# A change to a kernel

A Trainium2 kernel in raw Bass. Each change is traced through the code before it is run; then its result is given, and at the end why.

## The inputs

The reference program's inputs, by name, type and shape:

~~~text
L0_attn_x: float32 [4, 1024, 256]
L0_attn_W_in: float32 [1024, 256]
L0_attn_conv_w: float32 [512, 1, 4]
L0_attn_conv_b: float32 [512]
L0_attn_W_x: float32 [96, 512]
L0_attn_W_dt: float32 [512, 64]
L0_attn_b_dt: float32 [512]
L0_attn_A_log: float32 [512, 16]
L0_attn_W_out: float32 [256, 512]
L0_ffn_w1: float32 [1024, 256]
L0_ffn_b1: float32 [1024]
L0_ffn_w2: float32 [256, 1024]
L0_ffn_b2: float32 [256]
L1_attn_Wq: float32 [256, 256]
L1_attn_Wk: float32 [256, 256]
L1_attn_Wv: float32 [256, 256]
L1_attn_Wo: float32 [256, 256]
L1_attn_bo: float32 [256]
L1_ffn_router_W: float32 [256, 15]
L1_ffn_router_b: float32 [15]
L1_ffn_sW1: float32 [256, 256]
L1_ffn_sb1: float32 [256]
L1_ffn_sW2: float32 [256, 256]
L1_ffn_sb2: float32 [256]
L1_ffn_eW1: float32 [15, 256, 256]
L1_ffn_eb1: float32 [15, 256]
L1_ffn_eW2: float32 [15, 256, 256]
L1_ffn_eb2: float32 [15, 256]
~~~

## The kernel

This version passes the check below. Parts that the changes do not touch are left out, as marked.

~~~python
import numpy as np
import concourse.bass as bass
from concourse import mybir
from contextlib import ExitStack
FP32 = mybir.dt.float32
BF16 = mybir.dt.bfloat16
FP32R = mybir.dt.float32r
ALU = mybir.AluOpType
ACT = mybir.ActivationFunctionType
AX = mybir.AxisListType
NB = 4
SEQ = 1024
TOK = NB * SEQ
D = 256
CH = 512
# ... lines 16 to 20 left out
    def __init__(self, sb, p, res=None, nrm=None):
# ... lines 22 to 46 left out
def ln_moments(nc, dve, ln, lns, step, count, mean_scale=0.5):
    dve.wait_ge(lns.steps, count[0])
    step(nc.vector.tensor_tensor(ln.mean[:, :], ln.stats[:, :, 1], ln.stats[:, :, 4], ALU.add))
    step(nc.vector.tensor_tensor(ln.diff[:, :], ln.stats[:, :, 1], ln.stats[:, :, 4], ALU.subtract))
    step(nc.vector.tensor_tensor(ln.var[:, :], ln.stats[:, :, 2], ln.stats[:, :, 5], ALU.add))
    dve.wait_ge(lns.steps, count[0])
    step(nc.vector.tensor_tensor(ln.diff[:, :], ln.diff[:, :], ln.diff[:, :], ALU.mult))
    step(nc.vector.tensor_scalar(ln.var[:, :], ln.var[:, :], 1.0 / D, EPS, ALU.mult, ALU.add))
    step(nc.vector.tensor_scalar(ln.mean[:, :], ln.mean[:, :], mean_scale, None, ALU.mult))
    dve.wait_ge(lns.steps, count[0])
    step(nc.vector.scalar_tensor_tensor(ln.var[:, :], ln.diff[:, :], 0.25, ln.var[:, :], ALU.mult, ALU.add))
# ... lines 58 to 73 left out
def ln_pe(nc, pe, ln, lns, P, bank, ident, c):
    pe.wait_ge(lns.done, (c + 2) * 4)
    for k in range(2):
        for t in range(4):
            last = nc.tensor.transpose(P[:, bank + k, t * 128:(t + 1) * 128], ln.nrm[:, t, k * 128:(k + 1) * 128],
                                       ident[:, :])
    last.then_inc(lns.turned, 1)
def ln_act(nc, act, ln, lns, P, bank, XN, XT, c):
    act.wait_ge(lns.done, (c + 2) * 4)
    nc.scalar.copy(XN[:, bass.ds(c * 4, 4), :], ln.nrm[:, :, :])
    act.wait_ge(lns.turned, c + 1)
    nc.scalar.copy(XT[:, :, bass.ds(c * CH, CH)], P[:, bank:bank + 2, :]).then_inc(lns.stored, 1)
def mamba_phase(nc, XN, P, ident, x_tok, x_feat, w_in, conv_w, conv_b, w_x, w_dt, b_dt, a_log, w_out, bc_scratch):
    ctx = ExitStack()
    with ctx:
        def sb(name, shape, dt=FP32):
            return ctx.enter_context(nc.sbuf_tensor(name, shape, dt))
# ... lines 91 to 179 left out
        def _(sync):
# ... lines 181 to 204 left out
            for dst, src in ((conv_b_sb[:, :], conv_b), (w_x_sb[:, :, :], w_x), (w_dt_sb[:, :], w_dt),
                             (b_dt_sb[:, :], b_dt), (a_exp[:, :, :], a_log)):
                sync.dma_start(dst, src).then_inc(small_loaded, 16)
            for dst, src in ((w_in_sb[:, :, 512:1024], w_in[:, :, 512:1024]), (w_out_sb[:, :, :], w_out)):
                sync.dma_start(dst, src).then_inc(late_loaded, 16)
# ... lines 210 to 336 left out
        def _(act):
# ... lines 338 to 342 left out
            def keep_xs(c, pair):
# ... lines 344 to 348 left out
                bank = xs_bank(c, 2 * pair)
                nc.scalar.copy(xs[:, 2 * pair:2 * pair + 2, 3:CH + 3], P[:, bank:bank + 2, :]).then_inc(xs_ready, 1)
# ... lines 351 to 354 left out
            def keep_xdbl(c):
                act.wait_ge(xdbl_ready, c + 1)
                nc.scalar.copy(low[:, :], P[0:64, xdbl_bank(c), :]).then_inc(low_ready, 1)
                if not none_before(c):
                    act.wait_ge(scratch_written, c * 16)
                nc.scalar.copy(bc_own[64:96, :], P[64:96, xdbl_bank(c), :]).then_inc(bc_own_ready, 1)
# ... lines 361 to 398 left out
            def normalise(c):
                act.wait_ge(shift_ready, c + 1)
                nc.scalar.copy(spare[:, 0:1], ident[:, 0:1])
# ... lines 402 to 500 left out
        def _(dve):
# ... lines 502 to 519 left out
            def finish_delta(c, par, m):
                dve.wait_ge(sp_step, c * 4 + (4 if m else 3))
                nc.vector.scalar_tensor_tensor(delta[par][:, m, :], z[par][:, m, :], 0.0, sp[:, m, :],
                                               ALU.max, ALU.add).then_inc(delta_ready, 1)
            def scan(c, b, half, dt, q, r):
# ... lines 525 to 538 left out
                nc.vector.tensor_tensor_scan(out, P[:, r, :], dbu[:, r, :], initial,
                                             ALU.mult, ALU.add).then_inc(h_ready, 1)
# ... lines 541 to 565 left out
            def add_residual(c, pair):
# ... lines 567 to 570 left out
                nc.vector.tensor_tensor(here, P[:, SIDE + pair, :].rearrange("p (t d) -> p t d", d=D), here,
                                        ALU.add).then_inc(res_added, 1)
# ... lines 573 to 608 left out
def ffn_phase(nc, XN, XT, P, ident, w1, b1, w2, b2_all):
    MT = 8
    ctx = ExitStack()
    with ctx:
        def sb(name, shape, dt=FP32):
            return ctx.enter_context(nc.sbuf_tensor(name, shape, dt))
# ... lines 615 to 659 left out
        def _(sync):
# ... lines 661 to 669 left out
            for dst, src in ((b1_sb, b1), (b2_sb, b2_all.partition_broadcast(128))):
                sync.dma_start(dst[:, :], src).then_inc(w2_loaded, 16)
# ... lines 672 to 675 left out
        def _(pe):
            def up(c, par, first=False):
                pe.wait_ge(x_lo_ready, c + 1)
                for m in range(MT):
                    if not (first and m < 4):
# ... lines 681 to 687 left out
            def down(c, par, first):
                if first:
# ... lines 690 to 713 left out
            def step(c, par, first=False, last=False, more=True):
# ... lines 715 to 718 left out
                down(c, par, first)
                if not first:
# ... lines 721 to 736 left out
            step(0, 0, first=True)
# ... lines 738 to 745 left out
        def _(act):
            def x_high(c, par):
# ... lines 748 to 750 left out
                nc.scalar.copy(spare[:, 0:1], ident[:, 0:1])
                nc.scalar.copy(XT[:, :, bass.ds(c * CH, CH)], P[:, TURN:TURN + 2, :]).then_inc(x_kept, 1)
                act.wait_ge(x_kept, c + 1)
                nc.scalar.copy(spare[:, 1:2], ident[:, 0:1])
                nc.scalar.copy(x_hi[par][:, :, :], XT[:, :, bass.ds(c * CH, CH)]).then_inc(x_hi_ready, 1)
            def gelus(c, par, fresh=False):
                for m in range(MT):
# ... lines 758 to 768 left out
                    nc.scalar.copy(h_hi[par][:, m, :], h[:, m % 4, :]).then_inc(h_hi_ready, 1)
            def step(c, par, first=False, last=False, turn=True, more=True):
                if not last:
                    gelus(c + 1, 1 - par, first)
# ... lines 773 to 786 left out
            step(0, 0, first=True, turn=False)
# ... lines 788 to 805 left out
                                            ALU.subtract).then_inc(h_lo_ready, 1)
            def step(c, par, last=False, turn=True, more=True):
                if not last:
                    lows(c + 1, 1 - par)
                if turn:
                    ln_pool(nc, pool, ln, lns, c - 1)
                if more:
                    x_low(c + 2, par)
            x_low(0, 0)
            x_low(1, 1)
            pool.wait_ge(lns.half, 1)
            lows(0, 0)
            step(0, 0, turn=False)
            step(1, 1)
            with nc.gpsimd.Fori(1, NCH // 2 - 1) as j:
                step(j * 2, 0)
                step(j * 2 + 1, 1)
            step(NCH - 2, 0, more=False)
            step(NCH - 1, 1, last=True, more=False)
            ln_pool(nc, pool, ln, lns, NCH - 1)
        @block.vector
        def _(dve):
            ln_start(nc, ln, lns)
            nc.vector.memset(ones[:, :], 1.0).then_inc(ones_ready, 1)
            dve.wait_ge(w1_loaded, 16)
            nc.vector.scalar_tensor_tensor(w1_abs, w1_sb[:, :, :], -1.0, w1_sb[:, :, :], ALU.mult, ALU.max).then_inc(abs_ready, 1)
            dve.wait_ge(w2_loaded, 48)
            nc.vector.scalar_tensor_tensor(w2_abs[:, :, :], w2_sb[:, :, :], -1.0, w2_sb[:, :, :], ALU.mult, ALU.max).then_inc(abs_ready, 1)
            dve.wait_ge(means_summed, 1)
            nc.vector.tensor_scalar(alpha1[:, :], P[:, DOWN + 1, 0:2 * MT].rearrange("p (m two) -> p m two", two=2)[:, :, 0],
                                    1.0 / D, None, ALU.mult).then_inc(alpha1_ready, 1)
            dve.wait_ge(alpha2_ready, 1)
            with nc.vector.Fori(0, NCH) as c:
                dve.wait_ge(down_ready, c + 1)
                dve.wait_ge(lns.done, (c + 1) * 4)
                nc.vector.tensor_tensor(ln.res[:, :, :], two_banks(P, DOWN), over_tiles(alpha2),
                                        ALU.mult).then_inc(res_step, 1)
                dve.wait_ge(res_step, c * 3 + 1)
                nc.vector.tensor_tensor(ln.res[:, :, :], ln.res[:, :, :], over_tiles(b2_sb), ALU.add).then_inc(res_step, 1)
                dve.wait_ge(res_step, c * 3 + 2)
                nc.vector.tensor_tensor(ln.res[:, :, :], ln.res[:, :, :], XN[:, bass.ds(c * 4, 4), :],
                                        ALU.add).then_inc(res_step, 1)
                dve.wait_ge(res_step, c * 3 + 3)
                ln_dve(nc, dve, ln, lns, c)
def attn_phase(nc, XN, XT, P, ident, wqk, wv, wo, bo, masks):
    HD = 16
    QT = SEQ // 128
    ROWS = 6 * HD
    SLOTS_Q = (0, 0, 0, 1, 1, 2)
    SLOTS_K = (0, 1, 2, 0, 1, 0)
# ... lines 856 to 861 stand in the diff
    GLOBAL = (True, False, True, False)
    NQ = NB * 4
    MAX_GLOBAL = [(i, 0, min((i + 1) * 128, CH)) for i in range(4)]
    for i in range(4, QT):
        MAX_GLOBAL += [(i, 0, CH), (i, CH, (i + 1) * 128 - CH)]
    MAX_COUNT = [4 * (len(MAX_GLOBAL) if g else QT // 2) for g in GLOBAL]
    EXP_GLOBAL = [[(0, 0, 0)], [(1, 0, 0), (3, 0, 384)], [(2, 0, 0), (6, 1, 256)], [(0, 1, 0)], [(1, 1, 0)],
                  [(2, 1, 0)], [(3, 1, 0)], [(4, 1, 0)], [(5, 1, 0), (7, 1, 384)]]
    STEPS = [len(EXP_GLOBAL) if g else QT // 2 for g in GLOBAL]
    TICKS = sum(STEPS)
    FIRST = [sum(STEPS[:p]) for p in range(4)]
    SEQUENCE = [(p, n) for p in range(4) for n in range(STEPS[p])]
    LAST = NB * TICKS
    def queries(j, chunk):
        first = max(j * 128, chunk * CH)
        return first, (chunk + 1) * CH - first
    def max_base(Q):
        return (Q // 4) * sum(MAX_COUNT) + sum(MAX_COUNT[:Q % 4])
    MAX_AT = {}
    for first, offset, each, ticks in ((2, 2, 6, 8), (11, 3, 4, 4), (15, 4, 6, 8), (24, 5, 4, 4)):
        for k in range(ticks):
            MAX_AT[first + k] = (offset, each * k, each)
    def maxima_at(b, l):
        if l in (0, 1):
            offset, first, each = MAX_AT[26 + l]
            Q = 4 * (b - 1) + offset
        elif l in MAX_AT:
            offset, first, each = MAX_AT[l]
            Q = 4 * b + offset
        else:
            return 0, []
        return Q, list(range(first, first + each)) if 0 <= Q < NQ else []
    TURN_AT = {2: 1, 10: 2, 15: 3, 23: 4}
    QK_AT = {3: (3, 0), 4: (3, 1), 7: (4, 0), 8: (4, 1), 15: (5, 0), 16: (5, 1), 20: (6, 0), 21: (6, 1)}
    OUT_AT = {6: 0, 9: 1, 10: 2, 11: 3}
    V_AT = {12: 0, 13: 1, 14: 2, 17: 3}
    FLIP_AT = {18: (0, 0), 19: (0, 1), 22: (1, 0), 24: (1, 1)}
    STATS_AT = {10: 0, 13: 1}
    NORMALISE_AT = {12: 0, 15: 1}
    MEAN_SENT_AT = {2: 1, 10: 2, 15: 3, 23: 4}
    SEND_AT = {6: 3, 10: 4, 18: 5, 23: 6}
    FILL_AT = {8: 3, 12: 4, 21: 5, 25: 6}
    def turn_at(b, l):
        Q = 4 * b + TURN_AT.get(l, -NQ * 2)
        return Q if 0 <= Q < NQ else None
    def qk_at(b, l):
        offset, half = QK_AT.get(l, (-NQ * 2, 0))
        return (4 * b + offset, half) if 0 <= 4 * b + offset < NQ else None
    def out_at(b, l):
        return (b - 1, OUT_AT[l]) if l in OUT_AT and 0 <= b - 1 < NB else None
    def v_at(b, l):
        return (b + 1, V_AT[l]) if l in V_AT and 0 <= b + 1 < NB else None
    def flip_at(b, l):
        return (b - 1, FLIP_AT[l]) if l in FLIP_AT and 0 <= b - 1 < NB else None
    def chunk_at(table, b, l):
        return (b - 1) * 2 + table[l] if l in table and 0 <= b - 1 < NB else None
    def quad_at(table, b, l):
        Q = 4 * b + table.get(l, -NQ * 2)
        return Q if 0 <= Q < NQ else None
    def step_at(T):
        return (T // TICKS,) + SEQUENCE[T % TICKS] if 0 <= T < LAST else None
    def ended_at(T):
        if 0 <= T < LAST:
            b, p, n = step_at(T)
            if n == STEPS[p] - 1:
                return 4 * b + p
        return None
    ALL_TICKS = [(b, l) for b in range(-1, NB + 1) for l in range(TICKS)]
    SIDE_JOB = {}
    for b, l in ALL_TICKS:
        for kind, what in (("turn", turn_at(b, l)), ("qk", qk_at(b, l)), ("out", out_at(b, l)), ("v", v_at(b, l)),
                           ("flip", flip_at(b, l))):
            if what is not None:
                SIDE_JOB[kind, what] = len(SIDE_JOB)
    ctx = ExitStack()
    with ctx:
        def sb(name, shape, dt=FP32):
            return ctx.enter_context(nc.sbuf_tensor(name, shape, dt))
        def sem(name):
            return ctx.enter_context(nc.semaphore(name))
        wqk_sb = sb("a_wqk_sb", [128, 2, 4 * 128])
        wv_sb = sb("a_wv_sb", [128, 2, D])
        wo_sb = sb("a_wo_sb", [128, 4, D])
        bo_sb = sb("a_bo_sb", [128, D])
# ... lines 946 to 951 stand in the diff
        qs = [sb(f"a_qs{i}", [128, 4, SEQ], BF16) for i in range(RING)]
        ks = [sb(f"a_ks{i}", [128, 4, SEQ], BF16) for i in range(RING)]
        vpad = [sb(f"a_vpad{i}", [128, QT, 16, HD + 1]) for i in range(2)]
        pT = [sb(f"a_pT{i}", [128, 4, CH]) for i in range(2)]
        mx = [sb(f"a_mx{i}", [128, 16, QT]) for i in range(2)]
        mx2 = [sb(f"a_mx2{i}", [128, 4, 4, 2]) for i in range(2)]
        spare = sb("a_spare", [128, 4])
        mrest = sb("a_mrest", [32, 128])
        mparts = sb("a_mparts", [32, 3, 128], BF16)
        oT = [sb(f"a_oT{i}", [128, SEQ]) for i in range(KEPT)]
        mask_in = pT[0][:, :, :].rearrange("p h n -> p (h n)")[:, 0:5 * 192].rearrange("p (m n) -> p m n", n=192)
        den_pack = sb("a_den_pack", [128, SEQ // 32])
        den = sb("a_den", [128, SEQ])
        shift = sb("a_shift", [128, 4])
        ln = LnTiles(sb, "a", XN, XN)
        scratch = nc.dram_tensor("a_scratch", [2, 128, 3, SEQ], BF16, kind="Internal").ap()
        inverses = nc.dram_tensor("a_inverses", [128, SEQ // 32], FP32, kind="Internal").ap()
        loaded = sem("a_loaded")
        const_dve = sem("a_const_dve")
        const_pool = sem("a_const_pool")
        mask_ready = sem("a_mask_ready")
        side_ready = sem("a_side_ready")
        side_free = sem("a_side_free")
        hi_ready = sem("a_hi_ready")
        rest_ready = sem("a_rest_ready")
        mid_ready = sem("a_mid_ready")
        lo_ready = sem("a_lo_ready")
        parts_out = sem("a_parts_out")
        stacked = [sem(f"a_stacked{i}") for i in range(RING)]
        stacked_keys = [sem(f"a_stacked_keys{i}") for i in range(RING)]
        s1_ready = sem("a_s1_ready")
        max_done = sem("a_max_done")
        mx_ready = sem("a_mx_ready")
        mhi_ready = sem("a_mhi_ready")
        mrest_ready = sem("a_mrest_ready")
        mmid_ready = sem("a_mmid_ready")
        mlo_ready = sem("a_mlo_ready")
        m_stacked = sem("a_m_stacked")
        v_ready = sem("a_v_ready")
        s2_ready = sem("a_s2_ready")
        p_ready = sem("a_p_ready")
        pv_done = sem("a_pv_done")
        sum_ready = sem("a_sum_ready")
        acc_kept = sem("a_acc_kept")
        den_packed = sem("a_den_packed")
        inv_ready = sem("a_inv_ready")
        inv_sent = sem("a_inv_sent")
        den_spread = sem("a_den_spread")
        o_ready = sem("a_o_ready")
        bo_added = sem("a_bo_added")
        res_added = sem("a_res_added")
        shift_ready = sem("a_shift_ready")
        lns = LnSems(sem, "a")
        SIDE, ACC, MAXIMA = 3, 4, 6
        block = ctx.enter_context(nc.Block())
        @block.sync
        def _(sync):
            sync.wait_ge(const_pool, 1)
            for dst, src in ((wqk_sb[:, :, :], wqk), (wv_sb[:, :, :], wv), (mask_in, masks), (wo_sb[:, :, :], wo),
                             (bo_sb[:, :], bo.partition_broadcast(128))):
                sync.dma_start(dst, src).then_inc(loaded, 16)
            def send_parts(Q):
                sync.wait_ge(lo_ready, Q * 2 + 2)
                if Q >= 2:
                    sync.wait_ge(stacked[(Q - 2) % RING], ((Q - 2) // RING + 1) * STACK_LOADS)
                    sync.wait_ge(stacked_keys[(Q - 2) % RING], ((Q - 2) // RING + 1) * STACK_LOADS)
                sync.dma_start(scratch[Q % 2], parts[:, :, :]).then_inc(parts_out, 16)
            def fill_stacks(Q):
                sync.wait_ge(parts_out, (Q + 1) * PARTS_SENT)
                if Q >= RING:
                    b, p = divmod(Q - RING, 4)
                    sync.wait_ge(s2_ready, 4 * (b * TICKS + FIRST[p] + STEPS[p]))
                for slot in range(6):
                    rows = slice(slot * HD, (slot + 1) * HD)
                    src = scratch[Q % 2, 0:64, SLOTS_Q[slot], :].rearrange("(h d) t -> d h t", d=HD)
                    sync.dma_start(qs[Q % RING][rows, :, :], src).then_inc(stacked[Q % RING], 16)
            def stack_maxima(Q):
                sync.wait_ge(mlo_ready, Q + 1)
                for p in range(3):
                    sync.dma_start(qs[Q % RING][ROWS + p:ROWS + p + 1, :, :], mparts[:, p, :]).then_inc(m_stacked, 16)
            def spread_inverses(Q):
                sync.wait_ge(inv_sent, (Q + 1) * 16)
                if Q:
                    sync.wait_ge(o_ready, Q)
                for h in range(4):
                    src = inverses[32 * h:32 * h + 32, :].rearrange("p n -> (p n)").partition_broadcast(HD)
                    sync.dma_start(den[32 * h:32 * h + HD, :], src).then_inc(den_spread, 16)
            for b, l in ALL_TICKS:
                if ended_at(b * TICKS + l - 4) is not None:
                    spread_inverses(ended_at(b * TICKS + l - 4))
                if quad_at(MEAN_SENT_AT, b, l) is not None:
                    stack_maxima(quad_at(MEAN_SENT_AT, b, l))
                if quad_at(SEND_AT, b, l) is not None:
                    send_parts(quad_at(SEND_AT, b, l))
                if quad_at(FILL_AT, b, l) is not None:
                    fill_stacks(quad_at(FILL_AT, b, l))
        @block.tensor
        def _(pe):
# ... lines 1050 to 1056 stand in the diff
            def turn_maxima(Q):
                side_bank(SIDE_JOB["turn", Q])
                pe.wait_ge(mx_ready, Q + 1)
                nc.tensor.transpose(P[:, SIDE, 0:128], mx[Q % 2][:, :, :].rearrange("p h i -> p (h i)"),
                                    ident[:, :]).then_inc(side_ready, 1)
            def project_qk(Q, half):
                side_bank(SIDE_JOB["qk", (Q, half)])
                b, i = Q // 4, ORDER[Q % 4]
                here = b * SEQ + half * CH
                for k in range(2):
                    last = nc.tensor.matmul(P[:, SIDE, :], wqk_sb[:, k, i * 128:(i + 1) * 128],
                                            XT[:, k, here:here + CH], start=(k == 0), stop=(k == 1))
                last.then_inc(side_ready, 1)
            def project_out(b, j):
                side_bank(SIDE_JOB["out", (b, j)])
                if j == 0:
                    pe.wait_ge(o_ready, (b + 1) * 4)
                for t in (2 * j, 2 * j + 1):
                    for p in range(4):
                        last = nc.tensor.matmul(P[:, SIDE, (t % 2) * D:(t % 2) * D + D],
                                                oT[(4 * b + p) % KEPT][:, t * 128:(t + 1) * 128], wo_sb[:, ORDER[p], :],
                                                start=(p == 0), stop=(p == 3))
                last.then_inc(side_ready, 1)
            def project_v(b, j):
                side_bank(SIDE_JOB["v", (b, j)])
                for t in (2 * j, 2 * j + 1):
                    here = b * SEQ + t * 128
                    for k in range(2):
                        last = nc.tensor.matmul(P[:, SIDE, (t % 2) * D:(t % 2) * D + D], XT[:, k, here:here + 128],
                                                wv_sb[:, k, :], start=(k == 0), stop=(k == 1))
                last.then_inc(side_ready, 1)
            def flip(b, half, k):
                side_bank(SIDE_JOB["flip", (b, (half, k))])
                if k == 0:
                    pe.wait_ge(lns.done, (b * 2 + half + 1) * 4)
                for t in range(4):
                    last = nc.tensor.transpose(P[:, SIDE, t * 128:(t + 1) * 128],
                                               XN[:, b * QT + half * 4 + t, k * 128:(k + 1) * 128], ident[:, :])
                last.then_inc(side_ready, 1)
            def scores1(Q, items):
                for item in items:
                    at = max_base(Q) + item
                    bank = MAXIMA + at % 2
                    q, k = qs[Q % RING], ks[Q % RING]
                    if item == 0:
                        pe.wait_ge(stacked[Q % RING], (Q // RING + 1) * STACK_LOADS)
                        pe.wait_ge(stacked_keys[Q % RING], (Q // RING + 1) * STACK_LOADS)
                    if at >= 2:
                        pe.wait_ge(max_done, at - 1)
# ... lines 1106 to 1127 stand in the diff
                Q, unit = 4 * b + p, 4 * T + h
                q, k = qs[Q % RING], ks[Q % RING]
                bank = unit % 3
                if n == 0 and h == 0:
                    pe.wait_ge(m_stacked, (Q + 1) * 48)
                if unit >= 3:
                    pe.wait_ge(p_ready, unit - 2)
                if GLOBAL[p]:
                    for j, chunk, col in EXP_GLOBAL[n]:
                        first, count = queries(j, chunk)
                        diagonal = first == j * 128
                        last = nc.tensor.matmul(P[:, bank, col:col + count], k[0:ROWS + 3, h, j * 128:(j + 1) * 128],
                                                q[0:ROWS + 3, h, first:first + count], start=True, stop=not diagonal)
                        if diagonal:
                            last = nc.tensor.matmul(P[:, bank, col:col + 128], eye[:, :], mask[:, 3, 0:128],
                                                    start=False, stop=True)
                else:
                    for j in (2 * n, 2 * n + 1):
                        count = min(192, SEQ - j * 128)
                        at = (j % 2) * 192
                        nc.tensor.matmul(P[:, bank, at:at + 192], eye[:, :], mask[:, 4, :], start=True, stop=False)
                        last = nc.tensor.matmul(P[:, bank, at:at + count], k[0:ROWS + 3, h, j * 128:(j + 1) * 128],
                                                q[0:ROWS + 3, h, j * 128:j * 128 + count], start=False, stop=True)
                last.then_inc(s2_ready, 1)
            def values(T):
                b, p, n = step_at(T)
                Q = 4 * b + p
                if n == 0:
                    if p == 0:
                        pe.wait_ge(v_ready, (b + 1) * 4)
                    if Q:
                        pe.wait_ge(acc_kept, Q)
                    for chunk in range(2):
                        nc.tensor.matmul(P[:, ACC + chunk, :], zeros[:, 0:128], zeros[:, :], start=True, stop=False)
                pe.wait_ge(p_ready, 4 * T + 4)
                if GLOBAL[p]:
                    items = [(j, chunk, queries(j, chunk)[0] - chunk * CH, col, queries(j, chunk)[1])
                             for j, chunk, col in EXP_GLOBAL[n]]
                else:
                    items = []
                    for j in (2 * n, 2 * n + 1):
                        for chunk in range(2):
                            lo = max(j * 128, chunk * CH)
                            hi = min(j * 128 + 192, (chunk + 1) * CH)
                            if lo < hi:
                                items.append((j, chunk, lo - chunk * CH, (j % 2) * 192 + lo - j * 128, hi - lo))
                for j, chunk, dst, col, count in items:
                    for h in range(4):
                        last = nc.tensor.matmul(P[32 * h:32 * h + HD + 1, ACC + chunk, dst:dst + count],
                                                vpad[b % 2][:, j, 4 * ORDER[p] + h, :], pT[T % 2][:, h, col:col + count],
                                                start=False, stop=False, tile_position=(0, 32 * h))
                last.then_inc(pv_done, 1)
                if n == STEPS[p] - 1:
                    for chunk in range(2):
                        last = nc.tensor.matmul(P[:, ACC + chunk, :], zeros[:, 0:128], zeros[:, :],
                                                start=False, stop=True)
                    last.then_inc(sum_ready, 1)
            for b, l in ALL_TICKS:
                T = b * TICKS + l
                Q1, items = maxima_at(b, l)
                for h in range(4):
                    if step_at(T + 1):
                        scores2(T + 1, h)
                    scores1(Q1, items[h * len(items) // 4:(h + 1) * len(items) // 4])
                    if h == 1 and turn_at(b, l) is not None:
                        turn_maxima(turn_at(b, l))
                if qk_at(b, l):
                    project_qk(*qk_at(b, l))
                if out_at(b, l):
                    project_out(*out_at(b, l))
                if v_at(b, l):
                    project_v(*v_at(b, l))
                if flip_at(b, l):
                    flip(b - 1, *flip_at(b, l)[1])
                if step_at(T):
                    values(T)
        @block.scalar
        def _(act):
# ... lines 1206 to 1212 stand in the diff
                b, p, n = step_at(T)
                unit = 4 * T + h
                count = CH if GLOBAL[p] else 384
                act.wait_ge(s2_ready, unit + 1)
                if h == 0 and T >= 2:
                    act.wait_ge(pv_done, T - 1)
                nc.scalar.activation(pT[T % 2][:, h, 0:count], P[:, unit % 3, 0:count], ACT.Exp).then_inc(p_ready, 1)
            def maxima_high(Q):
                act.wait_ge(side_ready, SIDE_JOB["turn", Q] + 1)
                if Q:
                    act.wait_ge(m_stacked, Q * 48)
                nc.scalar.activation(mparts[:, 0, :], P[0:32, SIDE, 0:128], ACT.Copy, scale=-1.0).then_inc(mhi_ready, 1)
            def maxima_middle(Q):
                act.wait_ge(mrest_ready, Q + 1)
                nc.scalar.copy(mparts[:, 1, :], mrest[:, :]).then_inc(mmid_ready, 1)
            def high(Q, half):
                act.wait_ge(side_ready, SIDE_JOB["qk", (Q, half)] + 1)
                if half == 0 and Q:
                    act.wait_ge(parts_out, Q * PARTS_SENT)
                nc.scalar.activation(parts[:, 0, half * CH:(half + 1) * CH], P[:, SIDE, :], ACT.Copy,
                                     scale=scale[:, 0:1]).then_inc(hi_ready, 1)
            def middle(Q, half):
                act.wait_ge(rest_ready, Q * 2 + half + 1)
                nc.scalar.copy(parts[:, 1, half * CH:(half + 1) * CH], rest[half][:, :]).then_inc(mid_ready, 1)
            def keep_v(b, j):
                act.wait_ge(side_ready, SIDE_JOB["v", (b, j)] + 1)
                if j == 0 and b >= 2:
                    act.wait_ge(pv_done, (b - 1) * TICKS)
                nc.scalar.copy(vpad[b % 2][:, 2 * j:2 * j + 2, :, 0:HD],
                               P[:, SIDE, :].rearrange("p (t h d) -> p t h d", t=2, d=HD)).then_inc(v_ready, 1)
                act.wait_ge(v_ready, b * 4 + j + 1)
                nc.scalar.copy(spare[:, 0:1], ident[:, 0:1]).then_inc(side_free, 1)
            def keep_flip(b, half, k):
                act.wait_ge(side_ready, SIDE_JOB["flip", (b, (half, k))] + 1)
                here = b * SEQ + half * CH
                nc.scalar.copy(XT[:, k, here:here + CH], P[:, SIDE, :]).then_inc(side_free, 1)
            def keep_sums(Q):
                act.wait_ge(sum_ready, Q + 1)
                if Q >= KEPT:
                    act.wait_ge(side_ready, SIDE_JOB["out", ((Q - KEPT) // 4, 3)] + 1)
                nc.scalar.copy(oT[Q % KEPT][:, :], P[:, ACC:ACC + 2, :].rearrange("p a n -> p (a n)")).then_inc(acc_kept, 1)
                act.wait_ge(acc_kept, Q + 1)
                if Q:
                    act.wait_ge(inv_sent, Q * 16)
                nc.scalar.dma_start(den_pack[:, :], oT[Q % KEPT][HD:128:32, :]).then_inc(den_packed, 16)
            def send_inverses(Q):
                act.wait_ge(inv_ready, Q + 1)
                if Q:
                    act.wait_ge(den_spread, Q * 64)
                nc.scalar.dma_start(inverses, den_pack[:, :]).then_inc(inv_sent, 16)
# ... lines 1263 to 1294 left out
        def _(pool):
# ... lines 1296 to 1303 left out
                if Q >= RING:
                    b, p = divmod(Q - RING, 4)
                    pool.wait_ge(s2_ready, 4 * (b * TICKS + FIRST[p] + STEPS[p]))
                for slot in range(6):
                    rows = slice(slot * HD, (slot + 1) * HD)
                    src = scratch[Q % 2, 64:128, SLOTS_K[slot], :].rearrange("(h d) t -> d h t", d=HD)
                    nc.gpsimd.dma_start(ks[Q % RING][rows, :, :], src).then_inc(stacked_keys[Q % RING], 16)
            def low(Q, half):
                cols = slice(half * CH, (half + 1) * CH)
                pool.wait_ge(mid_ready, Q * 2 + half + 1)
                nc.gpsimd.tensor_tensor(parts[:, 2, cols], rest[half][:, :], parts[:, 1, cols],
                                        ALU.subtract).then_inc(lo_ready, 1)
            def maxima_low(Q):
                pool.wait_ge(mmid_ready, Q + 1)
                nc.gpsimd.tensor_tensor(mparts[:, 2, :], mrest[:, :], mparts[:, 1, :],
                                        ALU.subtract).then_inc(mlo_ready, 1)
            def outputs(Q):
                pool.wait_ge(den_spread, (Q + 1) * 64)
                nc.gpsimd.tensor_tensor(oT[Q % KEPT][:, :], oT[Q % KEPT][:, :], den[:, :], ALU.mult).then_inc(o_ready, 1)
            def add_bo(b):
                here = XN[:, b * QT:(b + 1) * QT, :]
                nc.gpsimd.tensor_tensor(here, here, bo_sb[:, :].unsqueeze(1).to_broadcast([128, QT, D]),
                                        ALU.add).then_inc(bo_added, 1)
            def norm_shift(c):
                if c:
                    pool.wait_ge(lns.done, c * 4)
                ln_pool(nc, pool, ln, lns, c)
                pool.wait_ge(lns.rstd, c + 1)
                nc.gpsimd.tensor_tensor(shift[:, :], ln.mean[:, :], ln.rstd[:, :], ALU.mult).then_inc(shift_ready, 1)
            for b, l in ALL_TICKS:
                T = b * TICKS + l
                if turn_at(b, l) is not None and l in (10, 23):
                    maxima_low(turn_at(b, l))
                if l in (3, 16) and turn_at(b, l - 1) is not None:
                    maxima_low(turn_at(b, l - 1))
                if l and qk_at(b, l - 1):
                    low(*qk_at(b, l - 1))
                if quad_at(FILL_AT, b, l) is not None:
                    fill_keys(quad_at(FILL_AT, b, l))
                if ended_at(T - 5) is not None:
                    outputs(ended_at(T - 5))
                if chunk_at(STATS_AT, b, l) is not None:
                    norm_shift(chunk_at(STATS_AT, b, l))
                if l == 0 and 0 <= b < NB:
                    add_bo(b)
        @block.vector
        def _(dve):
            nc.vector.memset(ln.minus_half[:, :], -0.5).then_inc(lns.half, 1)
            for i in range(2):
                nc.vector.memset(mx[i][:, :, :], 0.0)
# ... lines 1354 to 1364 stand in the diff
                    dve.wait_ge(lo_ready, Q * 2 + half - 1)
                nc.vector.scalar_tensor_tensor(rest[half][:, :], P[:, SIDE, :], scale[:, 0:1],
                                               parts[:, 0, half * CH:(half + 1) * CH], ALU.mult,
                                               ALU.subtract).then_inc(rest_ready, 1)
                dve.wait_ge(rest_ready, Q * 2 + half + 1)
                nc.vector.memset(spare[:, 1:2], 0.0).then_inc(side_free, 1)
            def maxima(Q, items):
                for item in items:
                    at = max_base(Q) + item
                    bank = MAXIMA + at % 2
                    dve.wait_ge(s1_ready, at + 1)
                    if GLOBAL[Q % 4]:
# ... lines 1377 to 1388 stand in the diff
                    nc.vector.tensor_reduce(mx[Q % 2][:, 0:4, 4:8], mx2[Q % 2][:, :, :, :], axis=AX.X,
                                            op=ALU.max).then_inc(mx_ready, 1)
                else:
                    nc.vector.memset(spare[:, 2:3], 0.0).then_inc(mx_ready, 1)
            def maxima_rest(Q):
                dve.wait_ge(mhi_ready, Q + 1)
                nc.vector.scalar_tensor_tensor(mrest[:, :], P[0:32, SIDE, 0:128], -1.0, mparts[:, 0, :],
                                               ALU.mult, ALU.subtract).then_inc(mrest_ready, 1)
                dve.wait_ge(mrest_ready, Q + 1)
                nc.vector.memset(spare[:, 1:2], 0.0).then_inc(side_free, 1)
            def invert(Q):
                dve.wait_ge(den_packed, (Q + 1) * 16)
                nc.vector.reciprocal(den_pack[:, :], den_pack[:, :]).then_inc(inv_ready, 1)
            def add_residual(b, j):
                dve.wait_ge(side_ready, SIDE_JOB["out", (b, j)] + 1)
                dve.wait_ge(bo_added, b + 1)
                here = XN[:, b * QT + 2 * j:b * QT + 2 * j + 2, :]
                nc.vector.tensor_tensor(here, P[:, SIDE, :].rearrange("p (t d) -> p t d", d=D), here,
                                        ALU.add).then_inc(res_added, 1)
                dve.wait_ge(res_added, b * 4 + j + 1)
                nc.vector.memset(spare[:, 1:2], 0.0).then_inc(side_free, 1)
            def statistics(c):
                if c:
                    dve.wait_ge(shift_ready, c)
                count = [c * LN_STEPS]
                def step(ins):
                    ins.then_inc(lns.steps, 1)
                    count[0] = count[0] + 1
                for t in range(4):
                    step(nc.vector.bn_stats(ln.stats[:, t, :], XN[:, c * 4 + t, :]))
                ln_moments(nc, dve, ln, lns, step, count, -0.5)
            for b, l in ALL_TICKS:
                T = b * TICKS + l
                Q1, items = maxima_at(b, l)
                maxima(Q1, items[0:2])
                if l and qk_at(b, l - 1):
                    remainder(*qk_at(b, l - 1))
                if l and out_at(b, l - 1):
                    add_residual(*out_at(b, l - 1))
                if ended_at(T - 3) is not None:
                    invert(ended_at(T - 3))
                maxima(Q1, items[2:])
                if turn_at(b, l) is not None:
                    maxima_rest(turn_at(b, l))
                if items and items[-1] == MAX_COUNT[Q1 % 4] - 1:
                    maxima_end(Q1)
                if chunk_at(STATS_AT, b, l) is not None:
                    statistics(chunk_at(STATS_AT, b, l))
def moe_phase(nc, XN, XT, P, ident, router_w, router_b, w, b1, b2, pads, out):
    NE = 16
    NT = TOK // 128
    ctx = ExitStack()
    with ctx:
        def sb(name, shape, dt=FP32):
            return ctx.enter_context(nc.sbuf_tensor(name, shape, dt))
# ... lines 1444 to 1499 left out
        def _(sync):
            for dst, src in ((rw_sb[:, :, :], router_w), (rb_sb[:, :], router_b),
                             (b2_sb[:, :], b2), (probs[:, :, 15:24], pads[:, :, 0:9]),
                             (chosen[:, :, 3:8], pads[:, :, 0:5])):
                sync.dma_start(dst, src).then_inc(loaded, 16)
# ... lines 1505 to 1605 left out
        def _(act):
            act.wait_ge(loaded, ROUTER_LOADS)
            with nc.scalar.Fori(0, NCH // 2) as j:
                for p in range(2):
# ... lines 1610 to 1615 left out
                    nc.scalar.copy(x_hi[:, :, bass.ds(here, CH)], XT[:, :, bass.ds(here, CH)]).then_inc(x_hi_ready, 1)
            def split(i, e):
                act.wait_ge(w_loaded, (e + 1) * 16)
                nc.scalar.copy(w_hi[i][:, :, :], w_raw[:, :, :]).then_inc(w_hi_ready, 1)
# ... lines 1620 to 1622 left out
            for half in range(2):
                act.wait_ge(cw_turned, half + 1)
                nc.scalar.copy(cwT[:, 4 * half:4 * half + 4, :],
                               P[:, half, :].rearrange("p (c n) -> p c n", n=128)).then_inc(cwT_ready, 1)
            def relus(par, n, i):
                act.wait_ge(down_ready, n * 2 + 2)
                act.wait_ge(h_lo_ready, n * 2 + 2)
                for m in range(2):
# ... lines 1631 to 1634 left out
                    nc.scalar.copy(h_hi[par][:, m, :], hT[par][:, m, :]).then_inc(h_hi_ready, 1)
# ... lines 1636 to 1692 left out
        def _(dve):
# ... lines 1694 to 1710 left out
            nc.vector.tensor_reduce(top[:, :], logits, axis=AX.X, op=ALU.max).then_inc(route, 1)
# ... lines 1712 to 1715 left out
            nc.vector.tensor_reduce(total[:, :], expd[:, :, :], axis=AX.X, op=ALU.add).then_inc(route, 1)
# ... lines 1717 to 1736 left out
            with nc.vector.Fori(0, NCH // 2) as j:
                for p in range(2):
                    c = j * 2 + p
                    dve.wait_ge(bias_ready, c + 1)
                    nc.vector.tensor_tensor(XN[:, bass.ds(c * 4, 4), :], P[:, 4 - 4 * p:8 - 4 * p, 0:D],
                                            XN[:, bass.ds(c * 4, 4), :], ALU.add).then_inc(bias_added, 1)
            dve.wait_ge(cw_ready, 1)
            dve.wait_ge(bias_added, NCH)
            def add(par, n, c, e, last_expert):
                for t in range(4):
                    dve.wait_ge(down_ready, n * 2 + 4 + t // 2 + 1)
                    tile = c * 4 + t
                    dst = ln.res[:, t, :] if last_expert else XN[:, tile, :]
                    nc.vector.scalar_tensor_tensor(dst, P[:, 4 + 2 * par + t // 2, (t % 2) * D:(t % 2) * D + D],
                                                   cw[:, tile, bass.ds(e, 1)], XN[:, tile, :],
                                                   ALU.mult, ALU.add).then_inc(added, 1)
            with nc.vector.Fori(0, NE - 1) as e:
                with nc.vector.Fori(0, NCH // 2) as j:
                    dve.wait_ge(added, e * 32 + j * 8 + 8)
                    add(0, e * NCH + j * 2, j * 2, e, False)
                    add(1, e * NCH + j * 2 + 1, j * 2 + 1, e, False)
            with nc.vector.Fori(0, NCH // 2) as j:
                for par in range(2):
                    c = j * 2 + par
                    dve.wait_ge(lns.done, (c + 1) * 4)
                    add(par, (NE - 1) * NCH + c, c, NE - 1, True)
                    dve.wait_ge(added, (NE - 1) * 32 + c * 4 + 12)
                    ln_dve(nc, dve, ln, lns, c, stored, 16)
def block_kernel(nc, T, out):
    bc_scratch = nc.dram_tensor("bc_scratch", [2 * NS, CH], FP32, kind="Internal").ap()
    ctx = ExitStack()
    with ctx:
        XN = ctx.enter_context(nc.sbuf_tensor("XN", [128, TOK // 128, D], FP32))
        ident = ctx.enter_context(nc.sbuf_tensor("ident", [128, 128], FP32))
        P = ctx.enter_context(nc.psum_tensor("P", [128, 8, CH], FP32))
        ident_loaded = ctx.enter_context(nc.semaphore("ident_loaded"))
        with nc.Block() as block:
            @block.sync
            def _(sync):
                sync.dma_start(ident[:, :], T["eye"]).then_inc(ident_loaded, 16)
# ... lines 1777 to 1792 left out
def kernel(**inputs):
# ... lines 1794 to 1808 left out
    laid_out = {
        "eye": np.eye(128, dtype=np.float32),
# ... lines 1811 to 1844 left out
~~~

## The check

Each version is built for the chip and then run in the instruction-level simulator with its race detector on. The run must end, and the outputs must be finite and agree with the reference within bounds. A version can fail by a data race, a semaphore race, a deadlock, NaN or inf, wrong values, a read of memory that it has not written, or a refusal by the build. The simulator fills memory that was never written with NaN and refuses most reads of bytes that still belong to an earlier tile.

## Change 1, to the kernel above

~~~diff
--- before.py
+++ after.py
@@ -856,6 +856,7 @@
     STACK_LOADS = 6 * 16
     PARTS_SENT = 16
     WIN = 64
+    LOWEST = -3.0e38
     RING = 3
     KEPT = 5
     ORDER = (0, 2, 1, 3)
@@ -946,6 +947,7 @@
         scale = sb("a_scale", [128, 1])
         mask = sb("a_mask", [128, 5, 192], BF16)
         eye = sb("a_eye", [128, 128], BF16)
+        causal = sb("a_causal", [128, CH], BF16)
         zeros = sb("a_zeros", [128, CH], BF16)
         rest = [sb(f"a_rest{i}", [128, CH]) for i in range(2)]
         parts = sb("a_parts", [128, 3, SEQ], BF16)
@@ -1050,7 +1052,7 @@
             pe.wait_ge(loaded, 16 * 5)
             pe.wait_ge(const_dve, 4)
             pe.wait_ge(const_pool, 1)
-            pe.wait_ge(mask_ready, 2)
+            pe.wait_ge(mask_ready, 3)
             def side_bank(job):
                 if job:
                     pe.wait_ge(side_free, job)
@@ -1106,22 +1108,16 @@
                     if GLOBAL[Q % 4]:
                         h, n = divmod(item, len(MAX_GLOBAL))
                         t, first, keys = MAX_GLOBAL[n]
-                        diagonal = first + keys == (t + 1) * 128
                         last = nc.tensor.matmul(P[:, bank, 0:keys], q[0:ROWS, h, t * 128:(t + 1) * 128],
-                                                k[0:ROWS, h, first:first + keys], start=True, stop=not diagonal)
-                        if diagonal:
-                            last = nc.tensor.matmul(P[:, bank, keys - 128:keys], eye[:, :], mask[:, 0, 0:128],
-                                                    start=False, stop=True)
+                                                k[0:ROWS, h, first:first + keys], start=True, stop=True)
                     else:
                         h, n = divmod(item, QT // 2)
                         for t in (2 * n, 2 * n + 1):
                             col = (t % 2) * 192
                             cut = WIN if t == 0 else 0
-                            nc.tensor.matmul(P[:, bank, col:col + 192], eye[:, :], mask[:, 2 if t == 0 else 1, :],
-                                             start=True, stop=False)
                             last = nc.tensor.matmul(P[:, bank, col + cut:col + 192], q[0:ROWS, h, t * 128:(t + 1) * 128],
                                                     k[0:ROWS, h, t * 128 - WIN + cut:(t + 1) * 128],
-                                                    start=False, stop=True)
+                                                    start=True, stop=True)
                     last.then_inc(s1_ready, 1)
             def scores2(T, h):
                 b, p, n = step_at(T)
@@ -1206,7 +1202,8 @@
             act.wait_ge(loaded, 16 * 5)
             nc.scalar.copy(mask[:, :, :], mask_in).then_inc(mask_ready, 1)
             nc.scalar.copy(eye[:, :], ident[:, :]).then_inc(mask_ready, 1)
-            act.wait_ge(mask_ready, 2)
+            nc.scalar.copy(causal[:, CH - 128:CH], mask_in[:, 0, 0:128]).then_inc(mask_ready, 1)
+            act.wait_ge(mask_ready, 3)
             act.wait_ge(const_dve, 4)
             act.wait_ge(const_pool, 1)
             def exponential(T, h):
@@ -1354,11 +1351,13 @@
             for i in range(RING):
                 last = nc.vector.memset(ks[i][ROWS:ROWS + 3, :, :], 1.0)
             last.then_inc(const_dve, 1)
+            nc.vector.memset(causal[:, 0:CH - 128], 0.0)
             nc.vector.memset(zeros[:, :], 0.0).then_inc(const_dve, 1)
             nc.vector.memset(scale[0:64, :], 0.25).then_inc(const_dve, 1)
             nc.vector.memset(scale[64:128, :], 1.0).then_inc(const_dve, 1)
             dve.wait_ge(const_dve, 4)
             dve.wait_ge(lns.half, 1)
+            dve.wait_ge(mask_ready, 3)
             def remainder(Q, half):
                 dve.wait_ge(hi_ready, Q * 2 + half + 1)
                 if Q:
@@ -1377,12 +1376,20 @@
                         h, n = divmod(item, len(MAX_GLOBAL))
                         t, first, keys = MAX_GLOBAL[n]
                         dst = mx[Q % 2][:, h, t:t + 1] if t < 4 else mx2[Q % 2][:, h, t - 4, first // CH:first // CH + 1]
-                        nc.vector.tensor_reduce(dst, P[:, bank, 0:keys], axis=AX.X, op=ALU.max).then_inc(max_done, 1)
+                        if first + keys == (t + 1) * 128:
+                            nc.vector.tensor_tensor_reduce(P[:, bank, 0:keys], P[:, bank, 0:keys], causal[:, CH - keys:CH],
+                                                           1.0, LOWEST, ALU.add, ALU.max, dst).then_inc(max_done, 1)
+                        else:
+                            nc.vector.tensor_reduce(dst, P[:, bank, 0:keys], axis=AX.X, op=ALU.max).then_inc(max_done, 1)
                     else:
                         h, n = divmod(item, QT // 2)
-                        nc.vector.tensor_reduce(mx[Q % 2][:, h, 2 * n:2 * n + 2],
-                                                P[:, bank, 0:384].rearrange("p (a k) -> p a k", a=2),
-                                                axis=AX.X, op=ALU.max).then_inc(max_done, 1)
+                        for t in (2 * n, 2 * n + 1):
+                            cut = WIN if t == 0 else 0
+                            at_col = (t % 2) * 192 + cut
+                            scores = P[:, bank, at_col:at_col + 192 - cut]
+                            last = nc.vector.tensor_tensor_reduce(scores, scores, mask[:, 1, cut:192], 1.0, LOWEST,
+                                                                  ALU.add, ALU.max, mx[Q % 2][:, h, t:t + 1])
+                        last.then_inc(max_done, 1)
             def maxima_end(Q):
                 dve.wait_ge(max_done, max_base(Q) + MAX_COUNT[Q % 4])
                 if GLOBAL[Q % 4]:
~~~

### Trace

1. The hunks, in order.
 - Constant `LOWEST = -3.0e38`.
 - New SBUF buffer `causal`, [128, 512] BF16, 1024 bytes per partition.
 - PE start: `mask_ready` threshold 2 becomes 3.
 - `scores1`: the eye/mask matmuls go. Global items become one matmul over columns 0:keys. Local items become two, each `start=True, stop=True`, in bank 6 or 7.
 - ACT start: a third copy writes `causal[:, 384:512]` and increments `mask_ready`; the wait becomes 3.
 - DVE start: memset of `causal[:, 0:384]`, plus a wait for `mask_ready` 3.
 - `maxima`: diagonal global items and all local items use `tensor_tensor_reduce` in place in PSUM, with an accumulator output into `mx` or `mx2`.

2. Space. XN and XT take 32768 each and ident 512: 66048. The weights and bo add 11264, giving 77312. scale, mask, eye and zeros add 3204: 80516. rest and parts add 10240: 90756. qs and ks add 49152: 139908. vpad adds 17408 and pT 16384: 173700. mx, mx2, spare, mrest and mparts add 2576: 176276. oT, den_pack, den and shift add 24720: 200996. With `causal` the total is 202020, against about 208 KiB usable. The small LnTiles fields and padding are not all visible, but about 10 KiB remains.

3. Who writes `causal` before its first read? Columns 384:512 come from `nc.scalar.copy(causal[:, CH - 128:CH], mask_in[:, 0, 0:128])`, after `act.wait_ge(loaded, 16 * 5)`. Columns 0:384 come from the DVE memset. CH-128 = 384, so the halves meet without overlap. `mask_in` is a view of `pT[0]`. Can `exponential(0, 0)` overwrite it during the copy? ACT waits `mask_ready` 3 before its first exponential, and the third increment is this copy's. Closed.

4. The `causal` memset carries no increment. Its reader is on DVE, where a same-engine read after write can see stale data. DVE then issues the zeros memset and two scale memsets, each incrementing `const_dve`. With the ks increment the count is 4, and `dve.wait_ge(const_dve, 4)` follows. The Trainium skill's TensorE page gives the VectorE queue as strict FIFO, and its VectorE page says an op starts only once the pipe has emptied. The awaited later completions therefore cover the memset.

5. Does the new DVE wait close a cycle? `mask_ready` 3 needs ACT past `loaded` 80. That needs sync past `const_pool` 1. DVE has by then issued all four `const_dve` increments and `lns.half`, so an ACT or pool prologue waiting for either is served. The pool prologue is left out; the printed lines show no wait in it on later DVE work. ACT reaches its copies before its own `const_dve` wait. No cycle appears.

6. Could a `mask_ready` wait be met by the wrong increments? All three increments are on ACT, and PE, ACT and DVE all wait for the full 3. PE still reads `mask[:, 3]`, `mask[:, 4]` and `eye` in `scores2`, all written by then. DVE reads `mask[:, 1]` after the same count.

7. PE, global items. MAX_GLOBAL has 4 + 8 = 12 entries.
 - n=0: t=0, first 0, keys 128. DVE adds `causal[:, 384:512]`.
 - n=3: t=3, keys 512. DVE adds `causal[:, 0:512]`: 384 zeros, then the triangle, which matches the old `keys - 128:keys` placement.
 - n=4: t=4, first 0, keys 512. 512 is not 640, so a plain reduce, as before.
 - n=5: t=4, first 512, keys 128. 640 = 640, so masked.
 - n=11: t=7, first 512, keys 512. 1024 = 1024, masked in the last 128.
 The two conditions agree on each side. The old product `eye.T @ mask` put mask row p on partition p, so a direct add has the same orientation.

8. PE, local items. n=0: t=0 has cut 64 and writes columns 64:192; t=1 writes 192:384. The second `start=True` clears written-bits over the bank but not data, and the first group is already stopped, so its values remain. Are the unwritten columns 0:64 read? `at_col = 0 + 64`, width 128, gives 64:192. No. n=1: t=2 and t=3 write 0:192 and 192:384, read exactly. n=3: t=7 reads keys 832:1024, inside the stack.

9. Masks. For t=0 the old code added `mask[:, 2]`; the new one adds `mask[:, 1, 64:192]`. Column c stands for key t*128 - 64 + c. For c from 64 on, causality and window depend only on row and c, so these columns should match those of mask 2, while 0:64 are the keys before the sequence. The host table is left out, so equality of the data is not visible. Widths agree: 192 - 64 = 128.

10. Operands. `tensor_tensor_reduce` takes one PSUM input, fp32, and one SBUF input, bf16. The Trainium skill's PSUM page forbids a second PSUM tensor input and narrow writes; the output is fp32 in PSUM, so both rules hold. `dst` is [128, 1] fp32 in SBUF. For t >= 4 it is one element of `mx2[..., first // CH]`, index 0 or 1. With scale 1.0 and start LOWEST, add then max yields the masked maximum. LOWEST is finite in fp32. Each query has its own diagonal key, so the result is an ordinary score. The builder's signature and support for this op are not shown; the argument order is consistent with two values followed by two ALU ops.

11. PSUM reuse. DVE now also writes the bank. Item at=0 uses bank 6, at=1 bank 7; at=2 returns to bank 6 after `max_done` 1, and a middle item at=20 waits for 19, so items 0 to 18 are finished. The last item follows the same formula. In a local item only the second op increments. Can PE enter while the first still writes? Both run on the FIFO DVE queue, so the second's completion covers the first. DVE itself starts after `s1_ready` at+1, from the last matmul; matmuls complete in program order. One increment per item remains, so the counts hold. The in-place op reads and writes the same positions in step.

12. `maxima_end` waits for all of Q's `max_done`. Only then do the `mx2` reduction or the spare memset raise `mx_ready`, so PE's `turn_maxima` sees every accumulator result. Columns of `mx` for t 0 to 7 are all written, as before: local items write t=2n and 2n+1 separately.

13. Weighing. No certain fault appears. The riskiest new access is the in-place PSUM write by the first of two local reductions, closed by `last.then_inc(max_done, 1)` with `pe.wait_ge(max_done, at - 1)`. What remains open is whether the build or simulator accepts `tensor_tensor_reduce` with these arguments, and the unseen mask 1 and mask 2 data. The forecast is a pass, with a build refusal the chief alternative.

Verdict before the run: it passes the check (chance of passing: 77 in 100).

### Result

The version passed the check. It also gave the right result on a Trainium2 chip.

## Why change 1 passed

A near version failed with a data race:

~~~text
RaceCondition: Single-core race (core 0)
WRITE(a_masked) without proper synchronization with prior op WRITE(a_masked) which is DVE instruction #1340, but this WRITE is only synchronized with DVE instructions through #1339.
[cut]
~~~

From that version to this one:

~~~diff
--- before.py
+++ after.py
@@ -949,5 +949,4 @@
         eye = sb("a_eye", [128, 128], BF16)
         causal = sb("a_causal", [128, CH], BF16)
-        masked = sb("a_masked", [128, CH], BF16)
         zeros = sb("a_zeros", [128, CH], BF16)
         rest = [sb(f"a_rest{i}", [128, CH]) for i in range(2)]
@@ -1379,5 +1378,5 @@
                         dst = mx[Q % 2][:, h, t:t + 1] if t < 4 else mx2[Q % 2][:, h, t - 4, first // CH:first // CH + 1]
                         if first + keys == (t + 1) * 128:
-                            nc.vector.tensor_tensor_reduce(masked[:, 0:keys], P[:, bank, 0:keys], causal[:, CH - keys:CH],
+                            nc.vector.tensor_tensor_reduce(P[:, bank, 0:keys], P[:, bank, 0:keys], causal[:, CH - keys:CH],
                                                            1.0, LOWEST, ALU.add, ALU.max, dst).then_inc(max_done, 1)
                         else:
@@ -1388,8 +1387,7 @@
                             cut = WIN if t == 0 else 0
                             at_col = (t % 2) * 192 + cut
-                            last = nc.vector.tensor_tensor_reduce(masked[:, at_col:at_col + 192 - cut],
-                                                                  P[:, bank, at_col:at_col + 192 - cut],
-                                                                  mask[:, 1, cut:192], 1.0, LOWEST, ALU.add, ALU.max,
-                                                                  mx[Q % 2][:, h, t:t + 1])
+                            scores = P[:, bank, at_col:at_col + 192 - cut]
+                            last = nc.vector.tensor_tensor_reduce(scores, scores, mask[:, 1, cut:192], 1.0, LOWEST,
+                                                                  ALU.add, ALU.max, mx[Q % 2][:, h, t:t + 1])
                         last.then_inc(max_done, 1)
             def maxima_end(Q):
~~~

The change could most easily have broken in the output of `tensor_tensor_reduce`. The elementwise result is never used, yet it is a write and must be ordered against the previous write of the same bytes.

Here it goes back into `P[:, bank, ...]` with `bank = MAXIMA + at % 2`. Before item `at`, DVE waits `s1_ready` at `at + 1`. PE raised that only after `pe.wait_ge(max_done, at - 1)`, so items 0 to `at - 2` are complete, the last user of this bank among them. Item `at - 1` may be pending, but it uses the other bank. The two writes inside a local item cover 0:192 (64:192 for t=0) and 192:384, which are disjoint.

The near version sent every item that adds a mask to the single buffer `masked`, at overlapping columns; the plain `tensor_reduce` items did not write it. The same chain leaves item `at - 1` uncovered. That is the message's gap: prior write #1340, synchronized only through #1339. The pair is likely a reduction of one item and an overlapping one of the next; the message names only #1340.

The deciding rule comes from the message: two DVE writes of the same bytes need a completion wait or an explicit drain between them, queue order not being enough. The Trainium skill calls the VectorE queue strict FIFO and measures only a stale read after a write, so harm from two writes to the never-read `masked` is not shown; the near version on a chip is not run.

The trace in hindsight. The forecast was right. Step 11 decided it: `max_done` at `at - 1` finishes items 0 to `at - 2`, so the bank's last user is done before PE refills it and DVE writes it.

The space sum recounts to 202020, and 4 + 8 = 12 global entries holds.

Step 11 does not contrast the alternating banks with one shared output buffer, which is where the near version failed. Step 4 leans on pipe emptying and states it too broadly: the Trainium skill warns that it is no data-visibility fence and that a next op which is not held starts earlier. The awaited later completions carry that step.

Steps 5 and 9 rest on left-out lines, the pool prologue and the mask table, and step 10 leaves the builder's support open. The pass settles all three for this version; the right chip result agrees.

To carry over. When a fused reduce on VectorE gains an elementwise output that nothing reads, trace that output as a write: find the completion wait that covers the last write of the same bytes. A wait chain that lags by one item protects two alternating banks but not one shared scratch buffer.
